# A change to a kernel

A Trainium2 kernel in raw Bass. Each change is traced through the code before it is run; then its result is given, and at the end why.

## The inputs

From the reference program:

~~~python
kernel_name = 'mk_gnn_resnorm_d4_gnn_r8_42ed6c'
~~~

The reference program's inputs, by name, type and shape:

~~~text
x: float32 [6250, 128]
src: int32 [206250]
dst: int32 [206250]
edge_attr_128: float32 [206250, 128]
L0_gnn_W: float32 [8, 128, 16]
L0_gnn_a: float32 [8, 32, 1]
L0_gnn_eb_w: float32 [8, 128]
L0_gnn_eb_b: float32 [8]
L0_gnn_eg_w: float32 [128, 128]
L0_gnn_eg_b: float32 [128]
L0_gnn_ln_g: float32 [128]
L0_gnn_ln_b: float32 [128]
L1_gnn_kernel: float32 [128, 128]
L1_gnn_kernel_attention: float32 [256, 1]
L2_gnn_global_feat: float32 [1, 128]
L2_gnn_W_c: float32 [384, 128]
L2_gnn_b_c: float32 [128]
L2_gnn_W1: float32 [128, 128]
L2_gnn_b1: float32 [128]
L2_gnn_W2: float32 [128, 128]
L2_gnn_b2: float32 [128]
L2_gnn_W3: float32 [128, 128]
L2_gnn_b3: float32 [128]
L3_gnn_W: float32 [128, 128]
L3_gnn_att: float32 [4, 64]
~~~

## The kernel

This version passes the check below. Parts that the changes do not touch are left out, as marked.

~~~python
from contextlib import ExitStack
import concourse.bass as bass
from concourse import mybir
ALU = mybir.AluOpType
ACT = mybir.ActivationFunctionType
F32 = mybir.dt.float32
I32 = mybir.dt.int32
BF16 = mybir.dt.bfloat16
AX = mybir.AxisListType
ds = bass.ds
P = 128
C = 128
# ... lines 13 to 15 left out
NBX = NB + 1
NP = NB * P
TE = -(-E // P)
G = 4
GE = TE // G
TR = -(-TE // P) * P
KR = TR // P
TS = TR
GS = TS // G
# ... lines 25 to 39 left out
def stage_constants(nc, v):
    s_set, s_cp, s_io, s_pe = v.sem("c_set"), v.sem("c_cp"), v.sem("c_io"), v.sem("c_iota")
    with nc.Block() as block:
        @block.gpsimd
        def _(pool):
            nc.gpsimd.iota(v.iota_i[:, :], [[1, P]], base=0, channel_multiplier=0).then_inc(s_io, 1)
            nc.gpsimd.iota(v.part_i[:, :], [[0, 1]], base=0, channel_multiplier=1).then_inc(s_io, 1)
            nc.gpsimd.iota(v.blk_i[:, :], [[P, NBX]], base=0, channel_multiplier=0).then_inc(s_io, 1)
            nc.gpsimd.iota(v.stepn_i[:, :], [[1, 512]], base=0, channel_multiplier=0).then_inc(s_io, 1)
        @block.sync
        def _(sp):
# ... lines 51 to 56 left out
            for row in (v.dst_row, v.sorted_row):
                sp.dma_start(row[:, 0:1], v.blank[:, 0:1]).then_inc(v.s_in, 16)
                sp.dma_start(row[:, TR * P + 1:TR * P + 2], v.blank[:, 0:1]).then_inc(v.s_in, 16)
# ... lines 60 to 67 left out
        def _(dve):
            nc.vector.memset(v.X[:, NB - 1:NBX, :], 0.0).then_inc(s_set, 1)
            nc.vector.memset(v.srci[:, TE - 1:TR], PADKEY).then_inc(s_set, 1)
            nc.vector.memset(v.dsti[:, TE - 1:TR], PADKEY).then_inc(s_set, 1)
# ... lines 72 to 76 left out
            nc.vector.tensor_copy(v.iota[:, :], v.iota_i[:, :]).then_inc(s_cp, 1)
            nc.vector.tensor_copy(v.part[:, :], v.part_i[:, :]).then_inc(s_cp, 1)
            nc.vector.tensor_copy(v.blk[:, :], v.blk_i[:, :]).then_inc(s_cp, 1)
            nc.vector.tensor_copy(v.stepn[:, :], v.stepn_i[:, :]).then_inc(s_cp, 1)
            dve.wait_ge(s_cp, 4)
            nc.vector.tensor_scalar(v.ident[:, :], v.iota[:, :], v.part[:, 0:1], None,
                                    ALU.is_equal).then_inc(s_cp, 1)
            nc.vector.tensor_scalar(v.before[:, :], v.iota[:, :], v.part[:, 0:1], None,
                                    ALU.is_gt).then_inc(s_cp, 1)
            nc.vector.tensor_scalar(v.after[:, :], v.iota[:, :], v.part[:, 0:1], None,
                                    ALU.is_lt).then_inc(s_cp, 1)
            dve.wait_ge(v.s_in, 256)
            nc.vector.tensor_copy(v.srck[:, :], v.srci[:, :]).then_inc(s_cp, 1)
            nc.vector.tensor_copy(v.dstk[:, :], v.dsti[:, :]).then_inc(s_cp, 1)
# ... lines 91 to 98 left out
            def _(dve):
                nc.vector.memset(ab[:, :], 0.0).then_inc(s_z, 1)
                dve.wait_ge(s_p, 1)
                nc.vector.tensor_copy(rhs[:, C:C + 2 * X8], ps[:, 0:2 * X8]).then_inc(s_e, 1)
            @block.sync
            def _(sp):
                sp.dma_start(wt[:, :], wt_dram).then_inc(s_d, 16)
                sp.dma_start(rhs[:, 0:C], w_dram).then_inc(s_d, 16)
                sp.wait_ge(s_z, 1)
                for row, first, n, col in vectors:
                    sp.dma_start(ab[first:first + n, col:col + 1], row).then_inc(s_d, 16)
            @block.tensor
            def _(pe):
                pe.wait_ge(s_d, 16 * (2 + len(vectors)))
                nc.tensor.matmul(ps[:, 0:2 * X8], wt[:, :], ab[:, :], start=True, stop=True).then_inc(s_p, 1)
RING = 2
def pipeline(eng, n, *parts, ring=RING):
    parts = [(p[0], p[1], p[2] if len(p) > 2 else n) for p in parts]
    t, end = 0, max(lag + items for _, lag, items in parts)
    while t < end:
# ... lines 119 to 128 left out
        else:
            for fn, lag, items in live:
                if t >= lag:
                    fn(t - lag, (t - lag) % ring, (t - lag) // ring)
            t += 1
def later(item, by=RING):
    return not isinstance(item, int) or item >= by
def chain(eng, sem):
    count = [0]
    def link(ins):
        count[0] += 1
        ins.then_inc(sem, 1)
        eng.wait_ge(sem, count[0])
# ... lines 142 to 148 stand in the diff
    with ExitStack() as mem:
        xs = mem.enter_context(nc.sbuf_tensor(name + "_xs", [P, R, C], F32))
        xt = mem.enter_context(nc.sbuf_tensor(name + "_xt", [P, R, P], F32))
# ... lines 152 to 157 stand in the diff
            def _(dve):
                def stage(b, u, use):
                    if later(b, R):
                        dve.wait_ge(s_t, b - R + 1)
                    nc.vector.tensor_scalar(xs[:, u, :], flat(v.X[:, ds(b, 1), :]), 0.0, None,
                                            ALU.add).then_inc(s_x, 1)
                def put(b, u, use):
# ... lines 165 to 171 stand in the diff
                    if later(b, R):
                        pe.wait_ge(s_xt, b - R + 1)
                    pe.wait_ge(s_x, b + 1)
# ... lines 175 to 181 left out
                pipeline(pe, NBX, (turn, 0), (product, 1), ring=R)
# ... lines 183 to 198 left out
            def _(sp):
                def store(b, u, use):
                    sp.wait_ge(s_row, b + 1)
                    sp.dma_start(out[:, ds(b, 1), :], row[:, u:u + 1, 0:W]).then_inc(s_st[u], 16)
                pipeline(sp, NBX, (store, 0), ring=R)
                for u in range(R):
                    sp.wait_ge(s_st[u], 16 * ((NBX - u + R - 1) // R))
def stage_steps(nc, v, name, count, groups, steps):
    s_dve, s_pe = v.sem(name + "_dve"), v.sem(name + "_pe")
    with ExitStack() as mem:
# ... lines 209 to 213 left out
        with nc.Block() as block:
            @block.tensor
            def _(pe):
                nc.tensor.matmul(ps[0:NBX, 0:1], count[:, 0:NBX], v.ones[:, 0:1], start=True,
                                 stop=True).then_inc(s_pe, 1)
                pe.wait_ge(s_dve, 5)
                nc.tensor.matmul(ps2[0:1, :], v.ones[0:NBX, 0:1], started[0:NBX, :], start=True,
                                 stop=True).then_inc(s_pe, 1)
            @block.vector
            def _(dve):
                link = chain(dve, s_dve)
                dve.wait_ge(s_pe, 1)
                size = float(G * P)
                link(nc.vector.tensor_scalar(first_i[0:NBX, :], ps[0:NBX, 0:1], 1.0 / size,
                                             -0.5 + 0.25 / size, ALU.mult, ALU.add))
                link(nc.vector.tensor_copy(first[0:NBX, :], first_i[0:NBX, :]))
                link(nc.vector.tensor_scalar(first[0:NBX, :], first[0:NBX, :], float(groups - 1), None, ALU.min))
                link(nc.vector.tensor_tensor(first[0:NBX, :], first[0:NBX, :], v.part[0:NBX, :], ALU.add))
                link(nc.vector.tensor_scalar(started[0:NBX, :], v.stepn[0:NBX, :], first[0:NBX, 0:1], None,
                                             ALU.is_ge))
                dve.wait_ge(s_pe, 2)
# ... lines 235 to 250 stand in the diff
                           skip_runtime_bounds_check_because="stage_steps makes group + block = step")
    return g, b
class Blocks:
    def __init__(self, nc, eng, steps, groups, lag, ring):
        self.nc, self.eng, self.steps, self.groups, self.lag, self.ring = nc, eng, steps, groups, lag, ring
        self.held = {}
    def load(self, k, u):
        g, b = step_of(self.nc, self.eng, self.steps, k, self.groups)
        self.held[u] = b
        return g, b
    def again(self, k, u):
        if isinstance(k, int) or u + self.lag >= self.ring:
# ... lines 263 to 266 left out
def stage_expand(nc, v, name, keys, steps, n_steps, groups, width, per_edge, scatter=None, gather=None):
    s_zero, s_oh, s_t, s_oht = v.sem(name + "_z"), v.sem(name + "_oh"), v.sem(name + "_t"), v.sem(name + "_oht")
    s_got, s_add = v.sem(name + "_got"), v.sem(name + "_add")
    R = 8
    with ExitStack() as mem:
        sb = lambda n, s, d=F32: mem.enter_context(nc.sbuf_tensor(name + n, s, d))
        oh = sb("_oh", [P, R, G, P])
# ... lines 274 to 280 left out
        with nc.Block() as block:
            if scatter:
                @block.gpsimd
                def _(pool):
                    scatter.pool(pool)
                @block.sync
                def _(sp):
                    scatter.sync(sp)
            if gather:
                @block.gpsimd
                def _(pool):
                    gather.pool(pool)
                @block.sync
                def _(sp):
                    gather.sync(sp)
            @block.vector
            def _(dve):
# ... lines 298 to 300 left out
                def onehot(k, u, use):
# ... lines 302 to 304 left out
                    nc.vector.scalar_tensor_tensor(
                        oh[:, u, :, :], v.iota[:, None, :].broadcast_to([P, G, P]), v.blk[:, ds(b, 1)],
                        keys[:, ds(g * G, G), None].broadcast_to([P, G, P]), ALU.add,
                        ALU.is_equal).then_inc(s_oh, 1)
# ... lines 309 to 318 left out
                side = [(gather.scores(dve), 1, GS)] if gather else []
                pipeline(dve, n_steps, (onehot, 0), (add, 3), *side, ring=R)
            @block.tensor
            def _(pe):
                def turn(k, u, use):
                    pe.wait_ge(s_oh, k + 1)
# ... lines 325 to 329 left out
                def look(k, u, use):
# ... lines 331 to 334 left out
                    for j in range(G):
                        last = nc.tensor.matmul(psx[u % 4][:, j * X8:(j + 1) * X8], oht[:, u, j * P:(j + 1) * P],
                                                flat(v.scores[:, ds(b, 1), :]), start=True, stop=True)
                    last.then_inc(s_got, 1)
                pipeline(pe, n_steps, (turn, 0), (look, 2), ring=R)
            @block.scalar
            def _(act):
                nc.scalar.preload_act_table(ACT.Copy)
                def copy(k, u, use):
                    act.wait_ge(s_t, k + 1)
                    if later(k, R):
                        act.wait_ge(s_got, k - R + 1)
                    nc.scalar.activation(oht[:, u, :], pst[u % 4][:, :], ACT.Copy).then_inc(s_oht, 1)
# ... lines 348 to 354 stand in the diff
        lo_i = sb("_lo_i", [P, TR], I32)
        ohlo = sb("_ohlo", [P, R, G, P], BF16)
        ohhi = sb("_ohhi", [P, R, G, NBX], BF16)
        ps = mem.enter_context(nc.psum_tensor("h_ps", [P, 512], F32))
        with nc.Block() as block:
            @block.vector
            def _(dve):
                link = chain(dve, s_split)
                link(nc.vector.tensor_scalar(lo_i[:, :], v.srci[:, :], P - 1, None, ALU.bitwise_and))
                link(nc.vector.tensor_copy(v.lo[:, :], lo_i[:, :]))
                link(nc.vector.tensor_tensor(v.hi[:, :], v.srck[:, :], v.lo[:, :], ALU.subtract))
                link(nc.vector.tensor_scalar(v.hi[:, :], v.hi[:, :], 1.0 / P, None, ALU.mult))
                def onehots(g, u, use):
                    if later(g, R):
                        dve.wait_ge(s_mm, g - R + 1)
# ... lines 370 to 386 stand in the diff
                    last.then_inc(s_mm, 1)
                pipeline(pe, GE, (count, 0), ring=R)
                nc.tensor.matmul(ps[:, 0:NBX], v.zeros[:, :], v.zeros[:, 0:NBX], start=False,
                                 stop=True).then_inc(s_end, 1)
def stage_bases(nc, v, hist, run, below):
    s, s_pe = v.sem("b_dve"), v.sem("b_pe")
    with ExitStack() as mem:
        sb = lambda n, s, d=F32: mem.enter_context(nc.sbuf_tensor("b" + n, s, d))
        h1, tot, incl, zr = sb("_h1", [P, NBX]), sb("_tot", [P, NBX]), sb("_incl", [P, NBX]), sb("_z", [P, NBX])
        ps = mem.enter_context(nc.psum_tensor("b_ps", [P, 512], F32))
        with nc.Block() as block:
# ... lines 398 to 409 left out
            def _(pe):
                pe.wait_ge(s, 2)
                nc.tensor.matmul(ps[:, 0:NBX], v.before[:, :], h1[:, :], start=True, stop=True)
                nc.tensor.matmul(ps[:, 64:64 + NBX], v.ones[:, :], h1[:, :], start=True, stop=True).then_inc(s_pe, 1)
def stage_gate_and_rank(nc, v, e_score, gated, run, posf):
    sem = v.sem
    R = 4
    s_w, s_split, s_bias = sem("g_w"), sem("g_split"), sem("g_bias")
# ... lines 418 to 421 left out
    s_oh, s_cnt, s_run, s_oht, s_ohtb = (sem("r_" + n) for n in ("oh", "cnt", "run", "oht", "ohtb"))
    s_q, s_qm, s_look, s_mul, s_pos = (sem("r_" + n) for n in ("q", "qm", "look", "mul", "pos"))
    with ExitStack() as mem:
# ... lines 425 to 432 left out
        ohlo, ohhi = sb("_ohlo", [P, R, G, P], BF16), sb("_ohhi", [P, R, G, NBX], BF16)
        oht, ohtb, qm = sb("_oht", [P, R, G * P]), sb("_ohtb", [P, R, G * P], BF16), sb("_qm", [P, R, G, P], BF16)
        cnt, mul = sb("_cnt", [P, R, G + 1, NBX]), sb("_mul", [P, 2, G, NBX])
# ... lines 436 to 440 left out
        with nc.Block() as block:
            @block.sync
            def _(sp):
                sp.dma_start(wg[:, 0:C], v.eg_wt).then_inc(s_w, 16)
                sp.dma_start(wg[:, C:W], v.eb_wt).then_inc(s_w, 16)
                for h in range(H):
                    sp.dma_start(b1[:, 0, h * W:h * W + C], v.eg_b).then_inc(s_w, 16)
                    sp.dma_start(b1[:, 0, h * W + C:(h + 1) * W], v.eb_b).then_inc(s_w, 16)
                sp.wait_ge(s_split, 5)
# ... lines 450 to 460 left out
                for u in range(R):
                    sp.wait_ge(s_ys[u], 16 * ((GE - u + R - 1) // R))
# ... lines 463 to 477 left out
            def _(pe):
                pe.wait_ge(s_w, 16 * (2 + 2 * H))
                pe.wait_ge(s_bias, 48)
                pe.wait_ge(s_split, 7)
# ... lines 482 to 493 left out
                def counts(g, u, use):
                    pe.wait_ge(s_oh, g * 2 + 2)
# ... lines 496 to 505 left out
                    last.then_inc(s_cnt, 1)
# ... lines 507 to 528 left out
            def _(act):
                nc.scalar.preload_act_table(ACT.Sigmoid)
                def index(g, u, use):
# ... lines 532 to 535 left out
                def sigmoid(g, u, use):
# ... lines 537 to 543 left out
                def turned(g, u, use):
                    if later(g, R):
                        act.wait_ge(s_look, g - R + 1)
                        act.wait_ge(s_q, g - R + 1)
# ... lines 548 to 554 stand in the diff
                dve.wait_ge(s_w, 16 * (2 + 2 * H))
                link = chain(dve, s_split)
                link(nc.vector.tensor_copy(b3[:, 0, :], b1[:, 0, :]))
                link(nc.vector.tensor_tensor(b1[:, 1, :], b1[:, 0, :], b3[:, 0, :], ALU.subtract))
# ... lines 559 to 563 left out
                def onehots(g, u, use):
# ... lines 565 to 567 left out
                    nc.vector.tensor_tensor(ohlo[:, u, :, :], v.iota[:, None, :].broadcast_to([P, G, P]),
                                            v.lo[:, ds(g * G, G), None].broadcast_to([P, G, P]),
                                            ALU.is_equal).then_inc(s_oh, 1)
                    nc.vector.tensor_tensor(ohhi[:, u, :, :], v.iota[:, None, 0:NBX].broadcast_to([P, G, NBX]),
                                            v.hi[:, ds(g * G, G), None].broadcast_to([P, G, NBX]),
                                            ALU.is_equal).then_inc(s_oh, 1)
                def running(g, u, use):
# ... lines 575 to 577 left out
                    dve.wait_ge(s_cnt, g + 1)
# ... lines 579 to 581 left out
                def earlier(g, u, use):
# ... lines 583 to 585 left out
                    nc.vector.tensor_tensor(qm[:, u, :, :], tiles(psq[:, :]),
                                            v.before[:, None, :].broadcast_to([P, G, P]), ALU.mult).then_inc(s_qm, 1)
                def choose(g, u, use):
# ... lines 589 to 591 left out
                    nc.vector.tensor_tensor(mul[:, u % 2, :, :], tiles(psl[:, 0:G * NBX]), ohhi[:, u, :, :],
                                            ALU.mult).then_inc(s_mul, 1)
# ... lines 594 to 596 left out
                def gated_rows(g, u, use):
# ... lines 598 to 602 left out
                    nc.vector.tensor_tensor(y[:, u, :, :], gate[:, u, :, :], xg[:, u, :, 0:C],
                                            ALU.mult).then_inc(s_y, 1)
                    nc.vector.tensor_tensor(
                        halves(es[:, u, :, :]),
                        psg[u % 2][:, :, 0:H * W].rearrange("p b (t c) -> p b t c", t=H)[:, :, :, C:W],
                        halves(xg[:, u, :, C:W]), ALU.add).then_inc(s_es, 1)
                def scores(g, u, use):
# ... lines 610 to 616 stand in the diff
class Scatter:
    R = 4
    def __init__(self, nc, v, posi, runi, posf, run, rows_out, ranges):
        self.ranges, self.done = ranges, [0] * self.R
# ... lines 621 to 625 left out
        with nc.Block() as block:
            @block.vector
            def _(dve):
                for (first, count), to in zip(ranges, posi):
                    nc.vector.tensor_copy(to[:, :], posf[:, first * G:(first + count) * G]).then_inc(s_pos, 1)
                nc.vector.tensor_copy(self.runi[:, :], run[:, :]).then_inc(s_pos, 1)
    def buffers(self, mem):
# ... lines 633 to 635 left out
        self.first, self.count = self.ranges[self.part]
# ... lines 637 to 642 left out
        self.s_ld = [v.sem(f"{self.name}_ld{u}") for u in range(self.R)]
        self.s_idx, self.s_one, self.s_set = (v.sem(f"{self.name}_{n}") for n in ("idx", "one", "set"))
        self.s_lp, self.s_pad = v.sem(self.name + "_lp"), v.sem(self.name + "_pad")
    def sync(self, sp):
        nc, v, R, er = self.nc, self.v, self.R, self.er
# ... lines 648 to 654 left out
        def load(n, u, use):
# ... lines 656 to 658 left out
            if isinstance(g, int) and g == GE - 1:
                sp.dma_start(er[:, u, 0:G - 1, 0:C], attr[:, ds(g * G, G - 1), :]).then_inc(self.s_ld[u], 16)
                sp.dma_start(er[0:ETAIL, u, G - 1, 0:C], v.attr[(TE - 1) * P:E, :]).then_inc(self.s_ld[u], 16)
            else:
                sp.dma_start(er[:, u, :, 0:C], attr[:, ds(g * G, G), :]).then_inc(self.s_ld[u], 16)
        pipeline(sp, self.count, (load, 0), ring=R)
        if self.loops is not None:
            sp.wait_ge(self.s_pad, 16 * (TS - LP))
    def pool(self, pool):
        nc, v, R, er, idx = self.nc, self.v, self.R, self.er, self.idx
# ... lines 669 to 671 left out
        if self.loops is not None:
# ... lines 673 to 678 left out
            nc.gpsimd.memset(loops[:, NB, C + 1:C + 3], float(PADKEY)).then_inc(s_lp, 1)
# ... lines 680 to 685 left out
        def scatter(n, u, use):
# ... lines 687 to 692 left out
            pool.wait_ge(self.s_ld[u], (use * 16 + 16) + (16 if isinstance(g, int) and g == GE - 1 else 0))
# ... lines 694 to 699 left out
        pipeline(pool, self.count, (scatter, 0), ring=R)
# ... lines 701 to 706 left out
def stage_flags(nc, v, name, row_dram, fl):
    s_ld, s, s_pe, s_cp = v.sem(name + "_ld"), v.sem(name + "_dve"), v.sem(name + "_pe"), v.sem(name + "_cp")
# ... lines 709 to 718 left out
            def _(sp):
                sp.dma_start(cur[:, :, :], view(1)).then_inc(s_ld, 16)
                sp.dma_start(prev[:, :, :], view(0)).then_inc(s_ld, 16)
                sp.dma_start(nxt[:, :, :], view(2)).then_inc(s_ld, 16)
# ... lines 723 to 741 left out
            def _(pe):
                pe.wait_ge(s, 10)
                for d in range(2):
                    for k in range(KR):
                        last = nc.tensor.transpose(ps[d][0:H, k // 4, (k % 4) * P:(k % 4 + 1) * P], a4[:, d, k, :],
                                                   v.ident[:, :])
                last.then_inc(s_pe, 1)
# ... lines 749 to 755 left out
            def _(pe):
                for n, (h, k) in enumerate(jobs):
                    if n >= 4:
                        pe.wait_ge(s_c, n - 3)
                    nc.tensor.transpose(ps[n % 4][:, 0:P], source(h, k), v.ident[:, :]).then_inc(s_t, 1)
            @block.scalar
            def _(act):
                for n, (h, k) in enumerate(jobs):
                    act.wait_ge(s_t, n + 1)
                    nc.scalar.activation(target(h, k), ps[n % 4][:, 0:P], ACT.Copy).then_inc(s_c, 1)
# ... lines 766 to 768 left out
        self.nc, self.v, self.fl, self.heads = nc, v, fl, fl.heads
# ... lines 770 to 772 left out
        self.before, self.behind = sb("_bef", [P, H, TR]), sb("_beh", [P, H, TR])
# ... lines 774 to 849 left out
            def _(dve):
                seg.dve_setup(dve, s0)
                dve.wait_ge(s0, 3)
                seg.dve(dve, 0)
                nc.vector.tensor_tensor(seg.before[:, :, :], seg.before[:, :, :], seg.behind[:, :, :],
                                        ALU.max).then_inc(s1, 1)
                dve.wait_ge(s1, 1)
                nc.vector.tensor_tensor(seg.before[:, :, :], seg.V[:, :, 1:1 + TR], seg.before[:, :, :],
                                        ALU.subtract).then_inc(s1, 1)
            @block.tensor
            def _(pe):
                seg.pe(pe, 0)
            @block.scalar
            def _(act):
                act.wait_ge(s1, 2)
                nc.scalar.activation(seg.behind[:, :, :], seg.before[:, :, :], ACT.Exp).then_inc(s2, 1)
        stage_turn(nc, v, name + "t", H, lambda h, k: seg.behind[:, h, k * P:(k + 1) * P],
                   lambda h, k: e[:, k * P:(k + 1) * P, first_head + h])
def stage_top8(nc, v, name, e, first_head, fl, top):
    H = fl.heads
    with ExitStack() as mem:
# ... lines 871 to 876 left out
        def knock_out(dve, it):
# ... lines 878 to 880 left out
            nc.vector.tensor_tensor(seg.before[:, :, :], seg.behind[:, :, :], seg.before[:, :, :],
                                    ALU.mult).then_inc(s_k, 1)
            dve.wait_ge(s_k, it * 4 + 3)
            nc.vector.scalar_tensor_tensor(V, seg.before[:, :, :], -2 * BIG, V, ALU.mult, ALU.add).then_inc(s_k, 1)
            dve.wait_ge(s_k, it * 4 + 4)
        with ExitStack() as banks, nc.Block() as block:
            seg.psum(banks)
            @block.vector
            def _(dve):
# ... lines 890 to 901 left out
                nc.vector.tensor_scalar(seg.behind[:, :, :], V, -1.5 * BIG, None, ALU.is_lt).then_inc(s1, 1)
                dve.wait_ge(s1, 3)
                dve.wait_ge(s2, 1)
                nc.vector.tensor_tensor(seg.before[:, :, :], orig[:, :, :], seg.behind[:, :, :],
                                        ALU.mult).then_inc(s1, 1)
            @block.tensor
            def _(pe):
                seg.pe(pe, 0)
                with pe.Fori(1, top) as it:
                    seg.pe(pe, it)
            @block.scalar
            def _(act):
                act.wait_ge(s1, 2)
                nc.scalar.activation(orig[:, :, :], orig[:, :, :], ACT.Exp).then_inc(s2, 1)
        stage_turn(nc, v, name + "t", H, lambda h, k: seg.before[:, h, k * P:(k + 1) * P],
                   lambda h, k: e[:, k * P:(k + 1) * P, first_head + h])
def stage_aggregate(nc, v, name, rows, keys, steps, n_steps, groups, weights, heads, acc, scatter=None):
    R = 8
    s_z, s_ld, s_oh = v.sem(name + "_z"), [v.sem(f"{name}_ld{u}") for u in range(R)], v.sem(name + "_oh")
    s_w, s_wc, s_mm, s_add = v.sem(name + "_w"), v.sem(name + "_wc"), v.sem(name + "_mm"), v.sem(name + "_add")
    width = C + heads
    with ExitStack() as mem:
        sb = lambda n, sh, d=F32: mem.enter_context(nc.sbuf_tensor(name + n, sh, d))
        buf = sb("_buf", [P, R, G, C])
        oh = sb("_oh", [P, R, G, P])
        wrow = sb("_wrow", [P, R, G, width])
        ps = [mem.enter_context(nc.psum_tensor(f"{name}_ps{u}", [P, 512], F32)) for u in range(4)]
        src = rows.rearrange("(t p) c -> p t c", p=P)
# ... lines 930 to 935 stand in the diff
                    scatter.pool(pool)
                @block.sync
                def _(sp):
                    scatter.sync(sp)
            @block.vector
            def _(dve):
                nc.vector.memset(acc[:, :, 0:width], 0.0).then_inc(s_z, 1)
                blocks = Blocks(nc, dve, steps, groups, 3, R)
                def prepare(k, u, use):
                    g, b = blocks.load(k, u)
                    if later(k, R):
                        dve.wait_ge(s_mm, k - R + 1)
                    nc.vector.scalar_tensor_tensor(
# ... lines 949 to 960 stand in the diff
                    if later(k, 1):
                        dve.wait_ge(s_add, k)
                    else:
# ... lines 964 to 966 left out
                pipeline(dve, n_steps, (prepare, 0), (add, 3), ring=R)
            @block.scalar
            def _(act):
                nc.scalar.preload_act_table(ACT.Copy)
                def load(k, u, use):
                    g, _ = step_of(nc, act, steps, k, groups)
                    if later(k, R):
                        act.wait_ge(s_w, k - R + 1)
                    act.dma_start(buf[:, u, :, :], src[:, ds(g * G, G), 0:C]).then_inc(s_ld[u], 16)
                    if later(k, R):
                        act.wait_ge(s_mm, k - R + 1)
# ... lines 978 to 982 left out
            def _(pe):
                def sums(k, u, use):
                    pe.wait_ge(s_oh, k + 1)
                    pe.wait_ge(s_w, k + 1)
# ... lines 987 to 992 left out
                    last.then_inc(s_mm, 1)
# ... lines 994 to 1005 left out
def stage_update(nc, v, name, acc, heads, floor, inner):
    s, s_rt, s_sq, s_ex, s_gb = (v.sem(f"{name}_{n}") for n in ("dve", "rt", "sq", "ex", "gb"))
    with ExitStack() as mem:
# ... lines 1009 to 1013 left out
        with nc.Block() as block:
            if inner == "norm":
                @block.sync
                def _(sp):
                    sp.dma_start(gb[:, 0, :], v.ln_g.broadcast_to([P, C])).then_inc(s_gb, 16)
                    sp.dma_start(gb[:, 1, :], v.ln_b.broadcast_to([P, C])).then_inc(s_gb, 16)
# ... lines 1020 to 1053 left out
            def _(act):
                if inner == "elu":
                    act.wait_ge(s_ex, 1)
                    nc.scalar.activation(T[:, :, :], T[:, :, :], ACT.Exp).then_inc(s_sq, 1)
                for n in range(1 + (inner == "norm")):
                    act.wait_ge(s_rt, n + 1)
                    nc.scalar.activation(r[:, :], r[:, :], ACT.Sqrt).then_inc(s_sq, 1)
# ... lines 1061 to 1064 left out
        def _(dve):
            nc.vector.memset(x[:, :, :], 0.0).then_inc(s, 1)
# ... lines 1067 to 1070 left out
        def _(dve):
            nc.vector.scalar_tensor_tensor(e, e, 0.2, e, ALU.mult, ALU.max).then_inc(s, 1)
def stage_clipped_attention(nc, v, keys, steps, acc):
    R = 8
    sem = v.sem
    s_z, s_idx, s_oh, s_t, s_oht, s_got = (sem("ca_" + n) for n in ("z", "idx", "oh", "t", "oht", "got"))
    s_sum, s_leaky, s_clip, s_exp, s_w = (sem("ca_" + n) for n in ("sum", "leaky", "clip", "exp", "w"))
    s_mm, s_add, s_one = (sem("ca_" + n) for n in ("mm", "add", "one"))
# ... lines 1079 to 1081 left out
    groups = GS
    with ExitStack() as mem:
        sb = lambda n, sh, d=F32: mem.enter_context(nc.sbuf_tensor("ca" + n, sh, d))
        idx, xg = sb("_idx", [P, R, G], I32), sb("_xg", [P, R, G, W])
        oh, oht = sb("_oh", [P, R, G, P]), sb("_oht", [P, R, G * P])
# ... lines 1087 to 1091 left out
        with nc.Block() as block:
            @block.sync
            def _(sp):
                def load(k, u, use):
                    g, _ = step_of(nc, sp, steps, k, groups)
                    if later(k, R):
                        sp.wait_ge(s_mm, k - R + 1)
                    sp.dma_start(row[:, u, :, C + 1:ROW], src[:, ds(g * G, G), 0:C]).then_inc(s_at[u], 16)
                pipeline(sp, KS, (load, 0), ring=R)
# ... lines 1101 to 1114 left out
            def _(act):
                def index(k, u, use):
# ... lines 1117 to 1121 left out
                def turned(k, u, use):
# ... lines 1123 to 1126 left out
                def weigh(k, u, use):
                    if later(k, R):
                        act.wait_ge(s_mm, k - R + 1)
                    act.wait_ge(s_clip, k + 1)
                    nc.scalar.activation(row[:, u, :, C], t[:, u, 2, :], ACT.Exp).then_inc(s_exp, 1)
                pipeline(act, KS, (index, 0), (turned, 0), (weigh, 4), ring=R)
            @block.vector
            def _(dve):
# ... lines 1135 to 1159 left out
                def weighted(k, u, use):
                    dve.wait_ge(s_exp, k + 1)
                    nc.vector.tensor_tensor(row[:, u, :, 0:C], xg[:, u, :, 0:C],
                                            row[:, u, :, C:C + 1].broadcast_to([P, G, C]),
                                            ALU.mult).then_inc(s_w, 1)
# ... lines 1165 to 1202 left out
class Gather:
    R = 4
# ... lines 1205 to 1207 left out
    def buffers(self, mem):
        nc, v, R, name = self.nc, self.v, self.R, self.name
# ... lines 1210 to 1212 left out
        self.idx = mem.enter_context(nc.sbuf_tensor(name + "_idx", [P, R, G], I32))
        self.xg = mem.enter_context(nc.sbuf_tensor(name + "_xg", [P, R, G, W], F32))
    def index(self, act):
        def index(g, u, use):
# ... lines 1217 to 1224 left out
        nc, v, R = self.nc, self.v, self.R
# ... lines 1226 to 1236 left out
        pipeline(pool, GS, (gather, 0), ring=R)
    def scores(self, dve):
        def scores(g, u, use):
# ... lines 1240 to 1250 left out
        pipeline(sp, GS, (store, 0), ring=self.R)
        for u in range(self.R):
            sp.wait_ge(self.s_st[u], 16 * ((GS - u + self.R - 1) // self.R))
def stage_sorted_keys(nc, v, taking):
    s_ld, s, s_t, s_c, s_st = (v.sem("k_" + n) for n in ("ld", "dve", "t", "c", "st"))
# ... lines 1256 to 1262 left out
            def _(sp):
                for n in range(KR):
                    sp.dma_start(meta[:, n * P:(n + 1) * P, :], view[:, n * P:(n + 1) * P, C:RW]).then_inc(s_ld, 16)
                sp.wait_ge(s_c, KR)
                sp.dma_start(v.sorted_row[:, 1:1 + TS * P].rearrange("a (k r p) -> r (a k) p", r=P, p=P),
                             rows[:, :, :]).then_inc(s_st, 16)
                sp.wait_ge(s_st, 16)
# ... lines 1270 to 1282 left out
            def _(pe):
                pe.wait_ge(s, 1)
                for k in range(KR):
                    if k >= 2:
                        pe.wait_ge(s_c, k - 1)
                    nc.tensor.transpose(ps[k % 2][:, 0:P], v.srck[:, k * P:(k + 1) * P], v.ident[:, :]).then_inc(s_t, 1)
# ... lines 1289 to 1292 left out
        def _(dve):
            link = chain(dve, s)
            e2, o2 = flat(e[:, :, :]), flat(other[:, :, :])
            link(nc.vector.tensor_tensor(e2, e2, o2, ALU.add))
            link(nc.vector.scalar_tensor_tensor(e2, e2, 0.2, e2, ALU.mult, ALU.max))
def stage_mlp(nc, v, aggr):
# ... lines 1299 to 1301 left out
    s_w, s_z = v.sem("m_w"), v.sem("m_z")
    names = ["wx", "wa", "wg", "m1", "m2", "m3"]
    with ExitStack() as mem:
        sb = lambda n, sh, d=F32: mem.enter_context(nc.sbuf_tensor("m" + n, sh, d))
        wt = {n: sb("_" + n, [P, C]) for n in names}
        gf, bc, b1, b2, b3 = sb("_gf", [P, 1]), sb("_bc", [P, 1]), sb("_b1", [P, 1]), sb("_b2", [P, 1]), sb("_b3", [1, C])
        xt, at, cc = sb("_xt", [P, NX]), sb("_at", [P, NX]), sb("_cc", [P, 1])
# ... lines 1309 to 1311 left out
            def _(sp):
                for n, src in (("wx", v.Wc[0:C, :]), ("wa", v.Wc[C:2 * C, :]), ("wg", v.Wc[2 * C:3 * C, :]),
                               ("m1", v.M1), ("m2", v.M2), ("m3", v.M3)):
                    sp.dma_start(wt[n][:, :], src).then_inc(s_w, 16)
                for t, src in ((gf, v.gf), (bc, v.bc), (b1, v.m1b), (b2, v.m2b), (b3, v.m3b)):
                    sp.dma_start(t[:, :], src).then_inc(s_w, 16)
            @block.tensor
            def _(pe):
                pe.wait_ge(s_w, 16 * 11)
                nc.tensor.matmul(psg[:, 0:1], wt["wg"][:, :], gf[:, :], start=True, stop=True).then_inc(s_z, 1)
            @block.vector
            def _(dve):
                dve.wait_ge(s_z, 1)
                nc.vector.tensor_tensor(cc[:, :], psg[:, 0:1], bc[:, :], ALU.add).then_inc(s_z, 1)
        def transposed(name, source, target):
            s_x, s_t, s_c = v.sem(name + "_x"), v.sem(name + "_t"), v.sem(name + "_c")
            with ExitStack() as m2:
                xs = m2.enter_context(nc.sbuf_tensor(name + "_xs", [P, RING, C], F32))
                ps = [m2.enter_context(nc.psum_tensor(f"{name}_ps{u}", [P, 512], F32)) for u in range(RING)]
                with nc.Block() as block:
                    @block.vector
                    def _(dve):
                        def stage(b, u, use):
# ... lines 1335 to 1338 left out
                        def put(b, u, use):
# ... lines 1340 to 1344 left out
                    def _(pe):
                        def turn(b, u, use):
                            pe.wait_ge(s_x, b + 1)
                            if later(b):
                                pe.wait_ge(s_c, b - 1)
                            nc.tensor.transpose(ps[u][:, 0:P], xs[:, u, :], v.ident[:, :]).then_inc(s_t, 1)
                        pipeline(pe, NBX, (turn, 0))
        def layer(name, terms, bias, out):
            s_mm, s_o = v.sem(name + "_mm"), v.sem(name + "_o")
            with ExitStack() as m2:
                ps = [m2.enter_context(nc.psum_tensor(f"{name}_ps{u}", [P, 512], F32)) for u in range(RING)]
                with nc.Block() as block:
                    @block.tensor
                    def _(pe):
                        def mm(c, u, use):
# ... lines 1360 to 1367 left out
                    def _(dve):
                        def add(c, u, use):
                            dve.wait_ge(s_mm, c + 1)
                            nc.vector.tensor_scalar(out[:, ds(c * CH, CH)], ps[u][:, 0:CH], bias[:, 0:1], None,
                                                    ALU.add).then_inc(s_o, 1)
                        pipeline(dve, NCH, (add, 0))
# ... lines 1374 to 1377 left out
                def _(dve):
                    link = chain(dve, s)
                    link(nc.vector.scalar_tensor_tensor(t[:, :], z[:, :], -1.0, z[:, :], ALU.mult, ALU.min))
                    link(nc.vector.tensor_scalar(z[:, :], z[:, :], 0.0, None, ALU.max))
                    dve.wait_ge(s2, 2)
                    link(nc.vector.tensor_tensor(z[:, :], z[:, :], t[:, :], ALU.add))
                @block.scalar
                def _(act):
                    act.wait_ge(s, 1)
                    nc.scalar.activation(t[:, :], t[:, :], ACT.Exp).then_inc(s2, 1)
                    act.wait_ge(s2, 1)
                    nc.scalar.activation(t[:, :], t[:, :], ACT.Ln, bias=1.0).then_inc(s2, 1)
# ... lines 1390 to 1396 left out
        s_x, s_mm, s_o = v.sem("mo_x"), v.sem("mo_mm"), v.sem("mo_o")
        xs = sb("_xs", [P, RING, P])
        ps = [mem.enter_context(nc.psum_tensor(f"mo_ps{u}", [P, 512], F32)) for u in range(RING)]
        with nc.Block() as block:
            @block.vector
            def _(dve):
                def stage(b, u, use):
                    if later(b):
                        dve.wait_ge(s_mm, b - 1)
                    nc.vector.tensor_scalar(xs[:, u, :], xt[:, ds(b * P, P)], 0.0, None, ALU.add).then_inc(s_x, 1)
                def put(b, u, use):
                    dve.wait_ge(s_mm, b + 1)
# ... lines 1409 to 1412 left out
            def _(pe):
                def mm(b, u, use):
                    pe.wait_ge(s_x, b + 1)
                    if later(b):
                        pe.wait_ge(s_o, b - 1)
                    nc.tensor.matmul(ps[u][:, 0:C], v.ones[0:1, :], b3[:, :], start=True, stop=False)
                    nc.tensor.matmul(ps[u][:, 0:C], xs[:, u, :], wt["m3"][:, :], start=False,
                                     stop=True).then_inc(s_mm, 1)
                pipeline(pe, NBX, (mm, 0))
# ... lines 1422 to 1424 left out
        def _(pool):
            for s in v.layer_sems:
                pool.sem_clear(s)
# ... lines 1428 to 1432 left out
    fl.heads = heads
# ... lines 1434 to 1437 left out
def build(nc, v):
    with ExitStack() as ctx:
# ... lines 1440 to 1442 left out
        v.sem = lambda name: v.layer_sems.append(nc.alloc_semaphore(name=name)) or v.layer_sems[-1]
# ... lines 1444 to 1446 left out
        v.s_in = v.pool_dma_sem("inputs")
        v.X = sb("X", [P, NBX, C])
        v.keys2 = sb("keys2", [P, 2, TR])
        v.dstk, v.srck = v.keys2[:, 0, :], v.keys2[:, 1, :]
        v.srci = sb("srci", [P, TR], I32)
        v.iota, v.part, v.blk, v.stepn = sb("iota", [P, P]), sb("part", [P, 1]), sb("blk", [P, NBX]), sb("stepn", [P, 512])
        v.ident, v.before, v.after = sb("ident", [P, P]), sb("before", [P, P]), sb("after", [P, P])
        v.ones, v.zeros = sb("ones", [P, P]), sb("zeros", [P, P])
        v.scores = sb("scores", [P, NBX, X8])
        v.rhs = sb("rhs", [P, C + 2 * X8])
        hist, run, below, count = (sb(n, [P, NBX]) for n in ("hist", "run", "below", "count"))
        steps_e, steps_s = sb("steps_e", [1, 2, 512], I32), sb("steps_s", [1, 2, 512], I32)
        v.table = dram("table", (NBX * P, W))
        v.src_row = dram("src_row", (1, TR * P), I32)
        v.dst_row = dram("dst_row", (1, TR * P + 2), I32)
        v.sorted_row = dram("sorted_row", (1, TR * P + 2), I32)
# ... lines 1463 to 1465 left out
        with ExitStack() as mem:
            v.iota_i, v.part_i = sb("iota_i", [P, P], I32, mem), sb("part_i", [P, 1], I32, mem)
            v.blk_i, v.stepn_i = sb("blk_i", [P, NBX], I32, mem), sb("stepn_i", [P, 512], I32, mem)
            v.padrow, v.blank = sb("padrow", [1, (TR * P - E) // 2], I32, mem), sb("blank", [1, 1], I32, mem)
            v.dsti = sb("dsti_in", [P, TR], I32, mem)
            stage_constants(nc, v)
# ... lines 1472 to 1479 stand in the diff
            stage_clear(nc, v, "ce", e_score)
            split = GE - (4 * (GE * 3 // 32) + 1)
            with ExitStack() as moved:
                runi = sb("runi", [P, NBX], I32, moved)
                ranges = [(0, split), (split, GE - split)]
                late = sb("pos_late", [P, (GE - split) * G], I32, moved)
                with ExitStack() as soon:
                    early = sb("pos_early", [P, split * G], I32, soon)
                    with ExitStack() as mem:
                        v.lo, v.hi, posf = (sb(n, [P, TR], F32, mem) for n in ("lo", "hi", "posf"))
# ... lines 1490 to 1493 left out
                        scatter = Scatter(nc, v, [early, late], runi, posf, run, v.sorted, ranges)
# ... lines 1495 to 1549 left out
            def _(sp):
                sp.dma_start(v.out[0:(NB - 1) * P, :].rearrange("(b p) c -> p b c", p=P),
                             v.X[:, 0:NB - 1, :]).then_inc(s_out, 16)
                sp.dma_start(v.out[(NB - 1) * P:N, :], v.X[0:TAIL, NB - 1, :]).then_inc(s_out, 16)
                sp.wait_ge(s_out, 32)
def dump(nc, v, acc, steps):
    s_dbg = v.sem("dbg")
    with nc.Block() as block:
        @block.sync
        def _(sp):
            sp.dma_start(v.out[:, :], v.table[0:N, 0:C]).then_inc(s_dbg, 16)
            sp.dma_start(v.dbg0[:, :], acc[:, :, :].rearrange("p b c -> p (b c)")).then_inc(s_dbg, 16)
            sp.dma_start(v.dbg2[:, :], v.X[:, :, :].rearrange("p b c -> p (b c)")).then_inc(s_dbg, 16)
            sp.wait_ge(s_dbg, 48)
# ... lines 1564 to 1596 left out
~~~

## The check

Each version is built for the chip and then run in the instruction-level simulator with its race detector on. The run must end, and the outputs must be finite and agree with the reference within bounds. A version can fail by a data race, a semaphore race, a deadlock, NaN or inf, wrong values, a read of memory that it has not written, or a refusal by the build. The simulator fills memory that was never written with NaN and refuses most reads of bytes that still belong to an earlier tile. The race detector takes semaphore waits and drains, with what follows from them, as order. Queue order serves between TensorE's matmuls and transposes, except in the row-tile case below; on another engine it does not order a compute instruction's write after an earlier compute instruction's read, whatever the distance. It also counts as data races, when nothing orders them, two engines on one PSUM bank and 32-partition quadrant, reads included; two matmuls from different row tiles of one tiling mode into one bank and quadrant; and two Pool instructions in which different Q7 cores both read or both write the same 16 partitions, the cores being counted from each operand's start partition. A wait on an engine's compute instruction covers its earlier compute instructions. Most reads of SBUF or PSUM bytes last written under another tensor's name are refused, padding included.

## Change 1, to the kernel above

~~~diff
--- before.py
+++ after.py
@@ -142,7 +142,7 @@
     return link
 def flat(ap):
     return ap.rearrange("p a c -> p (a c)")
-def stage_node_table(nc, v, name, rhs, table, scores):
+def stage_node_table(nc, v, name, rhs, table, scores, count=None):
     R = 4
     s_x, s_t, s_xt, s_h, s_row, s_sc = (v.sem(f"{name}_{n}") for n in ("x", "t", "xt", "h", "row", "sc"))
     s_st = [v.sem(f"{name}_st{u}") for u in range(R)]
@@ -152,6 +152,9 @@
         row = mem.enter_context(nc.sbuf_tensor(name + "_row", [P, R, W + X8], F32))
         pst = [mem.enter_context(nc.psum_tensor(f"{name}_pst{u}", [P, 512], F32)) for u in range(R)]
         psh = [mem.enter_context(nc.psum_tensor(f"{name}_psh{u}", [P, 512], F32)) for u in range(R)]
+        if count is not None:
+            s_cnt = v.sem(name + "_cnt")
+            junk = mem.enter_context(nc.sbuf_tensor(name + "_junk", [P, TR], F32))
         out = table.rearrange("(b p) w -> p b w", p=P)
         with nc.Block() as block:
             @block.vector
@@ -165,7 +168,13 @@
                     dve.wait_ge(s_row, b + 1)
                     nc.vector.tensor_scalar(flat(scores[:, ds(b, 1), :]), row[:, u, W:W + X8], 0.0, None,
                                             ALU.add).then_inc(s_sc, 1)
-                pipeline(dve, NBX, (stage, 0), (put, 2), ring=R)
+                def below(b, u, use):
+                    if later(b, 1):
+                        dve.wait_ge(s_cnt, b)
+                    nc.vector.tensor_scalar(junk[:, :], v.dstk, v.blk[:, ds(b, 1)], None, ALU.is_lt, ALU.add,
+                                            accum_out=count[:, ds(b, 1)]).then_inc(s_cnt, 1)
+                side = [(below, 0)] if count is not None else []
+                pipeline(dve, NBX, (stage, 0), *side, (put, 2), ring=R)
             @block.tensor
             def _(pe):
                 def turn(b, u, use):
@@ -235,16 +244,6 @@
                 link(nc.vector.tensor_scalar(row[:, 1, :], ps2[0:1, :], -1.0, None, ALU.add))
                 link(nc.vector.tensor_tensor(row[:, 0, :], v.stepn[0:1, :], row[:, 1, :], ALU.subtract))
                 link(nc.vector.tensor_copy(flat(steps[:, :, :]), flat(row[:, :, :])))
-def stage_count_dst(nc, v, count):
-    s = v.sem("cnt")
-    with nc.sbuf_tensor("cnt_junk", [P, TR], F32) as junk, nc.Block() as block:
-        @block.vector
-        def _(dve):
-            for b in range(NBX):
-                if b:
-                    dve.wait_ge(s, b)
-                nc.vector.tensor_scalar(junk[:, :], v.dstk[:, :], float(b * P), None, ALU.is_lt, ALU.add,
-                                        accum_out=count[:, b:b + 1]).then_inc(s, 1)
 def step_of(nc, eng, steps, k, groups):
     b = eng.value_load(steps[0:1, 1, ds(k, 1)], min_val=0, max_val=NBX - 1)
     g = nc.s_assert_within(k - b, 0, groups - 1,
@@ -348,7 +347,7 @@
                 side = [(gather.index(act), 0, GS)] if gather else []
                 pipeline(act, n_steps, *side, (copy, 0), ring=R)
 def stage_histogram(nc, v, hist):
-    s_split, s_oh, s_mm, s_end = v.sem("h_split"), v.sem("h_oh"), v.sem("h_mm"), v.sem("h_end")
+    s_split, s_oh, s_hi, s_mm, s_end = (v.sem("h_" + n) for n in ("split", "oh", "hi", "mm", "end"))
     R = 4
     with ExitStack() as mem:
         sb = lambda n, s, d=F32: mem.enter_context(nc.sbuf_tensor("h" + n, s, d))
@@ -370,17 +369,25 @@
                     nc.vector.tensor_tensor(ohlo[:, u, :, :], v.iota[:, None, :].broadcast_to([P, G, P]),
                                             v.lo[:, ds(g * G, G), None].broadcast_to([P, G, P]),
                                             ALU.is_equal).then_inc(s_oh, 1)
-                    nc.vector.tensor_tensor(ohhi[:, u, :, :], v.iota[:, None, 0:NBX].broadcast_to([P, G, NBX]),
-                                            v.hi[:, ds(g * G, G), None].broadcast_to([P, G, NBX]),
-                                            ALU.is_equal).then_inc(s_oh, 1)
                 pipeline(dve, GE, (onehots, 0), ring=R)
                 dve.wait_ge(s_end, 1)
                 nc.vector.tensor_copy(hist[:, :], ps[:, 0:NBX]).then_inc(s_end, 1)
+            @block.gpsimd
+            def _(pool):
+                pool.wait_ge(s_split, 4)
+                def onehots(g, u, use):
+                    if later(g, R):
+                        pool.wait_ge(s_mm, g - R + 1)
+                    nc.gpsimd.tensor_tensor(ohhi[:, u, :, :], v.iota[:, None, 0:NBX].broadcast_to([P, G, NBX]),
+                                            v.hi[:, ds(g * G, G), None].broadcast_to([P, G, NBX]),
+                                            ALU.is_equal).then_inc(s_hi, 1)
+                pipeline(pool, GE, (onehots, 0), ring=R)
             @block.tensor
             def _(pe):
                 nc.tensor.matmul(ps[:, 0:NBX], v.zeros[:, :], v.zeros[:, 0:NBX], start=True, stop=False)
                 def count(g, u, use):
-                    pe.wait_ge(s_oh, g * 2 + 2)
+                    pe.wait_ge(s_oh, g + 1)
+                    pe.wait_ge(s_hi, g + 1)
                     for j in range(G):
                         last = nc.tensor.matmul(ps[:, 0:NBX], ohlo[:, u, j, :], ohhi[:, u, j, :],
                                                 start=False, stop=False)
@@ -548,7 +555,7 @@
                     act.wait_ge(s_cnt, g + 1)
                     nc.scalar.activation(ohtb[:, u, :], pst[:, :], ACT.Copy).then_inc(s_ohtb, 1)
                     nc.scalar.activation(oht[:, u, :], pst[:, :], ACT.Copy).then_inc(s_oht, 1)
-                pipeline(act, GE, (index, 0), (turned, 2), (sigmoid, 2), ring=R)
+                pipeline(act, GE, (index, 0), (sigmoid, 2), (turned, 2), ring=R)
             @block.vector
             def _(dve):
                 nc.vector.tensor_copy(cnt[:, R - 1, G, :], run[:, :]).then_inc(s_run, 1)
@@ -610,7 +617,7 @@
                     dve.wait_ge(s_es, g + 1)
                     here = e_score[:, ds(g * G, G), :]
                     nc.vector.tensor_tensor(here, here, es[:, u, :, :], ALU.add).then_inc(s_acc, 1)
-                pipeline(dve, GE, (running, 1), (gated_rows, 1), (choose, 4), (onehots, 0), (earlier, 2),
+                pipeline(dve, GE, (choose, 4), (onehots, 0), (running, 1), (gated_rows, 1), (earlier, 2),
                          (scores, 2), (position, 4), ring=R)
                 dve.wait_ge(s_run, GE + 1)
                 nc.vector.tensor_copy(run[:, :], cnt[:, (GE - 1) % R, G, :])
@@ -930,6 +937,22 @@
         if scatter:
             scatter.buffers(mem)
         with nc.Block() as block:
+            def weigh(engine, queue, k, u, use, g):
+                queue.wait_ge(s_ld[u], use * 16 + 16)
+                engine.tensor_tensor(
+                    wrow[:, u, :, 0:C].rearrange("p t (h c) -> p t h c", h=heads),
+                    buf[:, u, :, :].rearrange("p t (h c) -> p t h c", h=heads),
+                    weights[:, ds(g * G, G), 0:heads][:, :, :, None].broadcast_to([P, G, heads, C // heads]),
+                    ALU.mult).then_inc(s_w, 1)
+            if not scatter:
+                @block.gpsimd
+                def _(pool):
+                    def weighted(k, u, use):
+                        g, _ = step_of(nc, pool, steps, k, groups)
+                        if later(k, R):
+                            pool.wait_ge(s_mm, k - R + 1)
+                        weigh(nc.gpsimd, pool, k, u, use, g)
+                    pipeline(pool, n_steps, (weighted, 0), ring=R)
             if scatter:
                 @block.gpsimd
                 def _(pool):
@@ -949,12 +972,8 @@
                         oh[:, u, :, :], v.iota[:, None, :].broadcast_to([P, G, P]), v.blk[:, ds(b, 1)],
                         keys[:, ds(g * G, G), None].broadcast_to([P, G, P]), ALU.add,
                         ALU.is_equal).then_inc(s_oh, 1)
-                    dve.wait_ge(s_ld[u], use * 16 + 16)
-                    nc.vector.tensor_tensor(
-                        wrow[:, u, :, 0:C].rearrange("p t (h c) -> p t h c", h=heads),
-                        buf[:, u, :, :].rearrange("p t (h c) -> p t h c", h=heads),
-                        weights[:, ds(g * G, G), 0:heads][:, :, :, None].broadcast_to([P, G, heads, C // heads]),
-                        ALU.mult).then_inc(s_w, 1)
+                    if scatter:
+                        weigh(nc.vector, dve, k, u, use, g)
                 def add(k, u, use):
                     _, b = blocks.again(k, u)
                     dve.wait_ge(s_mm, k + 1)
@@ -1472,8 +1491,7 @@
         stage_weights(nc, v, "w0", v.W0, v.W0t,
                       [(v.a0[h, 16 * s:16 * s + 16, :], 16 * h, 16, X8 * s + h) for h in range(8) for s in range(2)],
                       v.rhs)
-        stage_node_table(nc, v, "t0", v.rhs, v.table, v.scores)
-        stage_count_dst(nc, v, count)
+        stage_node_table(nc, v, "t0", v.rhs, v.table, v.scores, count)
         stage_steps(nc, v, "se", count, GE, steps_e)
         with ExitStack() as layer:
             e_score = sb("e_score", [P, TR, X8], F32, layer)
~~~

### Trace

1. Inventory, in the diff's order.
- `stage_node_table`: parameter `count`, semaphore `<name>_cnt`, buffer `_junk` [P, TR] F32, a DVE part `below` at lag 0 between `stage` and `put`.
- `stage_count_dst` is removed, with semaphore `cnt` and `cnt_junk`.
- `stage_histogram`: the `ohhi` compare moves from DVE to Pool; new semaphore `h_hi`; `s_oh` rises once per g; PE waits on both.
- `stage_gate_and_rank`: ACT runs `sigmoid` before `turned`; DVE moves `running` and `gated_rows` behind `choose` and `onehots`.
- `stage_aggregate`: without `scatter`, the weight product moves from DVE to Pool; `wrow`, `buf`, `s_ld`, `s_w` are touched.
- `build`: `count` is passed to the first node table and the separate call is dropped.

2. `below`, operands. The old immediate was `float(b * P)`; the new scalar is `v.blk[:, ds(b, 1)]`. `v.blk` is a copy of `iota(v.blk_i, [[P, NBX]], base=0, channel_multiplier=0)`, so column b holds 128·b on every partition: 0, 128, 256. It is fp32, [P, 1], and starts in quadrant 0 like `v.dstk`. The Trainium skill's page on scalar operands allows such a per-partition scalar. `v.dstk` is already the access pattern `v.keys2[:, 0, :]`, so dropping `[:, :]` changes no shape. `stage_constants` writes both under their own names in an earlier block.

3. `below`, loops. At b=0 `later(0, 1)` is false, so there is no wait, and `s_cnt` becomes 1. At b=1 the wait is `s_cnt >= 1`, at b=5 it is 5, and at b=NBX-1 it is NBX-1. Does `junk` meet a write-after-write race? The wait names the previous `below`, so no. Each trip writes a different `count` column, and all NBX columns get written. `stage_steps` reads `count` in a later block, at the place where the removed function had filled it. Can `below` block `stage` or `put`? It waits only on its own predecessor in the same queue, which has already issued.

4. Does the removal lose a name? The only printed use of `stage_count_dst` is the dropped call. `junk` is freed at the end of the `ExitStack`, outside the block, and nothing reads it. Its growth is one TR-wide fp32 row, small beside the larger stages.

5. Histogram, Pool side. `pool.wait_ge(s_split, 4)` covers the fourth `link`, which writes the final `v.hi`. Could another increment meet it? `s_split` receives exactly four increments, all through the DVE chain. All operands are SBUF: `v.iota` and `v.hi` fp32, `ohhi` BF16. The skill bars GpSimd only from PSUM and lists `TENSOR_TENSOR` among its work; both inputs convert through fp32 and the result is 0 or 1. Every operand starts at partition 0, so core k keeps partitions 16k to 16k+15 and no cores cross.

6. Histogram, counts. g=0: DVE brings `s_oh` to 1, Pool brings `s_hi` to 1, PE waits for 1 and 1. g=4 on slot 0: both producers wait `s_mm >= 1`, which the last matmul of g=0 gives. g=GE-1: PE waits GE on each semaphore. Was any consumer still expecting 2 per g? The only printed `s_oh` wait becomes `g + 1`. Is there a cycle? PE at g needs both producers at g, and these need PE only at g-4. DVE waits `s_end` after its last `ohlo`, and Pool does not depend on that. The PSUM bank is touched by PE, then by DVE after `s_end`, as before.

7. Gate stage, DVE tick t: now `choose(t-4)`, `onehots(t)`, `running(t-1)`, `gated_rows(t-1)`, `earlier(t-2)`, `scores(t-2)`, `position(t-4)`. At R=4, `onehots(t)` overwrites the `ohhi` slot that `choose(t-4)` reads. Is that a new write-after-read? The old list also put `choose` directly ahead of `onehots`, with no instruction between, so whatever separated them lies in left-out lines 565 to 567, which the diff leaves alone. The relevant pair was not moved.

8. Did another pair lean on waits in `running` or `gated_rows` that now come later? `mul` has two slots: `choose(t-4)` overwrites what `position(t-6)` at tick t-2 read. A `position` uses its own tick's product, so its wait for `s_mul` at tick t-1 names `choose(t-5)`, issued after `position(t-6)`; if that wait is in the left-out lines, it covers the read. The same reasoning carries `es`: `gated_rows(t-1)` overwrites what `scores(t-5)` read at tick t-3, and a `choose` product of tick t-2 lies between. For `ohlo`, `running(t-2)` at tick t-1 waits `s_cnt >= t-1`, which covers counts(t-4). For `cnt`, `running(t-1)` reuses the slot of t-5 and now follows `choose(t-4)`, which reads the lookup in `psl` of a later item. Some of the exact wait lines are left out.

9. Deadlock by the new order? `choose(t-4)` needs the PE lookup of t-4, hence `turned(t-4)` and `running(t-4)`, which DVE issued at tick t-3. Could PE sit ahead of that lookup on something needing `running(t-1)` or `gated_rows(t-1)`? Counts(t) would need `onehots(t)`, which stood behind `choose(t-4)` in the old order too. Counts(t-1) can at most need `running(t-2)` to release its bank, issued at tick t-1. The PE list in lines 507 to 528 is left out, so this closes only for the printed engines.

10. ACT: `sigmoid(g)` now precedes `turned(g)`. The danger is a gate matmul for g queued on PE behind a product that needs `ohtb(g)`. The old DVE order ran `gated_rows(g)`, which needs `sigmoid(g)`, ahead of `onehots(g+1)`. So PE had to issue gate(g) before counts(g+1). The `ohtb(g)` product feeds `earlier` at lag 2, so its natural place is later than gate(g). `turned(g)` itself waits `s_look` and `s_q` only to g-3. The swap therefore removes a wait from `gated_rows` and adds `turned` behind an early matmul. No cycle shows in the printed lines.

11. Aggregate, Pool path. `weigh` waits `s_ld[u] >= use*16 + 16`; with R=8, k=0 waits 16 on slot 0 and k=8 waits 32. ACT reissues into slot 0 for k=8 only after `s_w >= 1`, which Pool's product for k=0 gives after its read. So each `s_ld[u]` value has one DMA behind it and no buffer is overwritten early. `wrow` slot 0 at k=8 waits `s_mm >= 1` on Pool. PE still waits `s_oh >= k+1` and `s_w >= k+1`; DVE gives the first and Pool now the second. Each rises once per step, the last reaching `n_steps`.

12. Are two Pool programs placed in one block? `if not scatter` and `if scatter` exclude each other. With scatter, `weigh(nc.vector, dve, ...)` gives DVE the old wait and instruction, and `g` is still loaded there. Without it, Pool gets its own g from `step_of(nc, pool, ...)`, reading `steps` from an earlier block. The operands are three free dimensions, all SBUF: `buf`, `weights`, `wrow`; with one head the shapes are [P, G, 1, C]. Start partitions are 0 on all. Removing the DVE `s_ld` wait leaves only the `oh` write, guarded by `s_mm`, and it never touched `buf`.

13. Does `add` on DVE lose an order it had? It waits `s_mm >= k+1` and, from k=1, `s_add >= k`, both printed and untouched. A cycle would need Pool to wait on DVE, and Pool waits only on `s_ld` and on `s_mm` eight steps back. PE's step k-8 needs DVE's `oh(k-8)`, issued long before.

14. Forecast. The riskiest new access is Pool's write of `wrow` beside the ACT reload of `buf`; `pool.wait_ge(s_mm, k - R + 1)` closes the first and `act.wait_ge(s_w, k - R + 1)` the second. The main remaining doubt is the reordered gate stage, whose PE order and some waits are left out. No printed line leads to a failure, so a pass is forecast.

Verdict before the run: it passes the check (chance of passing: 82 in 100).

### Result

The version was refused by the build.

~~~text
AssertionError: tensor_tensor on nc.gpsimd: is_equal with in0 dt.float32, in1 dt.float32 and out dt.bfloat16 has no Pool-engine datapath: with a floating-point out the Pool engine runs only pow, or add, subtract and mult on floating-point inputs (neuron-cc: NCC_IBIR766 "the Pool engine only supports pow/add/subtract/mult for float TensorTensor", or NCC_IXCG966 / NCC_IXCG083 when in0 is a 32- or 64-bit integer); use nc.vector.tensor_tensor
  line 375, in stage_histogram: @block.gpsimd
  line 384, in _: pipeline(pool, GE, (onehots, 0), ring=R)
  line 132, in pipeline: fn(t - lag, (t - lag) % ring, (t - lag) // ring)
  line 381, in onehots: nc.gpsimd.tensor_tensor(ohhi[:, u, :, :], v.iota[:, None, 0:NBX].broadcast_to([P, G, NBX]),
~~~

## Trying a fix

The message refuses `is_equal` on `nc.gpsimd` with two fp32 inputs and a BF16 output; line 381 is the `ohhi` compare of `onehots`, and lines 375, 384 and 132 are the path to it. The quoted source stops after its first line; the full statement stands in the diff. A Pool `tensor_tensor` with a floating-point output runs only pow, add, subtract or mult. Step 5 checked memory, dtypes and cores, but not the operator. The change set this off by moving the compare from DVE to Pool.

A repair can use an engine that has this `tensor_tensor` compare, and VectorE is the one that the message names. Only this compare returns there, with its separate `s_hi`. The other new Pool instruction, in `weigh`, is `ALU.mult` into the F32 `wrow` and may stay.

~~~diff
--- before.py
+++ after.py
@@ -370,17 +370,10 @@
                                             v.lo[:, ds(g * G, G), None].broadcast_to([P, G, P]),
                                             ALU.is_equal).then_inc(s_oh, 1)
+                    nc.vector.tensor_tensor(ohhi[:, u, :, :], v.iota[:, None, 0:NBX].broadcast_to([P, G, NBX]),
+                                            v.hi[:, ds(g * G, G), None].broadcast_to([P, G, NBX]),
+                                            ALU.is_equal).then_inc(s_hi, 1)
                 pipeline(dve, GE, (onehots, 0), ring=R)
                 dve.wait_ge(s_end, 1)
                 nc.vector.tensor_copy(hist[:, :], ps[:, 0:NBX]).then_inc(s_end, 1)
-            @block.gpsimd
-            def _(pool):
-                pool.wait_ge(s_split, 4)
-                def onehots(g, u, use):
-                    if later(g, R):
-                        pool.wait_ge(s_mm, g - R + 1)
-                    nc.gpsimd.tensor_tensor(ohhi[:, u, :, :], v.iota[:, None, 0:NBX].broadcast_to([P, G, NBX]),
-                                            v.hi[:, ds(g * G, G), None].broadcast_to([P, G, NBX]),
-                                            ALU.is_equal).then_inc(s_hi, 1)
-                pipeline(pool, GE, (onehots, 0), ring=R)
             @block.tensor
             def _(pe):
~~~

DVE ran this compare before the change, so the build should accept it. For each g, DVE waits for `s_mm` once, then raises `s_oh` and `s_hi` by one each; PE waits for g + 1 on both, ending at GE. `link` has already waited for the fourth `s_split` increment, which covers `v.hi`. No buffer is added. The refusal came before the later stages were built, so the reordered gate stage and Pool's `weigh` could still hide a fault. Chance of passing: 82 in 100.

The patched version passed the check.

The run confirms the cure: with the `ohhi` compare on DVE, the build accepts the patched version and the check passes; it was not run on a chip. It gives up the move of that compare to Pool. The rest of the change stays, `s_hi` included. That semaphore is now raised by DVE after `s_oh` for the same g, so the wait on `s_hi` alone would also cover `ohlo`. One sentence of the try was too broad: DVE does not wait for `s_mm` at every g, because `later(g, R)` with R = 4 is false for g = 0 to 3, so the wait stands only from g = 4 on.

## Why change 1 failed

The rule comes from the message: a Pool `tensor_tensor` with a floating-point output runs only pow, or add, subtract and mult on floating-point inputs. The assertion fires while `onehots` is traced, so no semaphore or order matters. Before the change, the compare was issued through `nc.vector`, which this rule does not bind.

On a chip. The build refuses this version, so no program exists and nothing reaches a chip.

The trace in hindsight. Step 5 went wrong. It closed the legality of the moved compare with "The skill bars GpSimd only from PSUM and lists `TENSOR_TENSOR` among its work". An instruction that an engine has does not bring every ALU operation with it, and the step took the operation itself as granted.

Step 12 checked shapes and memory of the aggregate product but not its operation either; `ALU.mult` happens to be allowed.

Step 8's closing on `cnt` rests on inference, not on a printed wait. Step 6's count of one `s_oh` and one `s_hi` per g still holds in the patched version, where DVE raises both. The gate reordering that step 14 ranked as the main doubt is in the patched version too, and it passes. Step 14's "No printed line leads to a failure" is false for the same reason as step 5: the printed `nc.gpsimd.tensor_tensor` with `ALU.is_equal` is the line that the build refuses.

To carry over. When an elementwise instruction moves from VectorE to Pool, check the ALU operation together with input and output dtypes, not only the memory and partitions: by this message a Pool `tensor_tensor` with a floating-point output has no compare.
